# A change to a kernel

A Trainium2 kernel in raw Bass. Each change is traced through the code before it is run; then its result is given, and at the end why.

## The inputs

From the reference program:

~~~python
kernel_name = 'mk_seq_postln_d1_jaxref_r8_d91f28'
~~~

The reference program's inputs, by name, type and shape:

~~~text
L0_attn_x: float32 [8, 512, 256]
L0_attn_w_qkv: float32 [256, 768]
L0_attn_w_out: float32 [256, 256]
L0_ffn_gate_w: float32 [16, 256]
L0_ffn_gate_b: float32 [16]
L0_ffn_w1: float32 [16, 176, 256]
L0_ffn_b1: float32 [16, 176]
L0_ffn_w2: float32 [16, 256, 176]
L0_ffn_b2: float32 [16, 256]
L0_ffn_w3: float32 [16, 176, 256]
L0_ffn_b3: float32 [16, 176]
L0_ffn_ws1: float32 [352, 256]
L0_ffn_bs1: float32 [352]
L0_ffn_ws2: float32 [256, 352]
L0_ffn_bs2: float32 [256]
L0_ffn_ws3: float32 [352, 256]
L0_ffn_bs3: float32 [352]
~~~

## The kernel

This version passes the check below. Parts that the changes do not touch are left out, as marked.

~~~python
from contextlib import ExitStack
import numpy as np
import concourse.bass as bass
from concourse import mybir
P = 128
B, S, D = 8, 512, 256
HEADS, HD = 16, 16
E, H, HS, TOP_K = 16, 176, 352, 6
KD = D // P
QT = S // P
GH = 4
NG = HEADS // GH
SUBS = 8
STACK = 6 * HD
SHIFT_ROWS = 3
# ... lines 16 to 18 left out
T_ALL = B * S
# ... lines 20 to 37 left out
HT_TOK = HALF * P
# ... lines 39 to 45 left out
TWO_ONES = float(np.array([0x3F803F80], np.uint32).view(np.float32)[0])
# ... lines 47 to 51 left out
ST_BANKS, SM_BANKS = 2, 3
# ... lines 53 to 96 left out
    [2, 0, 2, 0, 1, 2, 1, 2],
]
NEXT_BATCH = ("q0", "k0", "q1", "k1", "v0", "v1")
QK = NEXT_BATCH[:4]
BATCH_BEFORE = ("t0", "t1", "p0", "p1", "x0", "x1", "r", "d")
K_BY_ACT = 1
PROLOGUE = ["q0", "k0", "q1", "k1", "v0", "v1", "m"]
EPILOGUE = list(BATCH_BEFORE)
WARM_UP, KEEP_WARM = 16, 8
SCATTERS_AT = {(0, 1): 1, (0, 4): 1, (0, 6): 1}
SCATTERS_AT.update({(1, s): 1 for s in (2, 3, 4, 5)})
SCATTERS_AT.update({(2, s): 1 for s in (0, 1, 2, 3, 6, 7)})
SCATTERS_AT.update({(3, s): 2 if s in (2, 4, 6) else 1 for s in range(SUBS)})
SCATTERS_LAST = {(0, s): 1 for s in (1, 2, 3, 4, 5, 6)}
SCATTERS_LAST.update({(1, s): 1 for s in (0, 2, 3, 4, 5)})
SCATTERS_LAST.update({(2, s): 1 for s in (0, 1, 2, 3, 6, 7)})
SCATTERS_LAST.update({(3, 0): 1, (3, 1): 1, (3, 2): 2, (3, 3): 1, (3, 4): 2})
RANK_AT = (0, 0)
SPLIT_BIAS_AT = {(1 + n // 4, 2 * (n % 4)): n for n in range(8)}
ROWS_TILE = 1
FIRST_W_AT = {(0, 4): 0, (1, 0): 1, (1, 4): 2, (2, 0): 3, (2, 6): 4, (3, 2): 5}
EPILOGUE_AT = {2: ("t0", "t1"), 4: ("p0", "p1"), 6: ("x0", "x1"), 8: ("r",), 10: ("d",)}
NORMALIZE_TILE, SOFTMAX_TILE, STORE_X1_TILE, RANK_TILE = 5, 9, 8, 10
SCATTERS_UP_TO_INVERSE = 9
TABLE_TILES = (11, 12, 14)
PADS_FROM = 14
W_ITEMS = ST + E
W_ORDER = (0, 1, 14, 2, 3, 4, 5, 6, 7, 8, 9, 10, 11, 12, 13, 15)
W_ITEM_AT = {2: 6, 4: 7, 6: 8, 9: 9, 12: 10, 14: 11, 16: 12, 18: 13, 20: 14}
W_LOAD_AT = {13: 12, 15: 13, 17: 14}
W_FRONT, W_ON_SP = max(W_ITEM_AT.values()) + 1, min(W_LOAD_AT.values())
LATE_W = W_ITEMS - W_FRONT
LATE_TURNS, END_TURNS = 2, 1
LATE_W_AT = {6 * m + 4 + half: (m, half) for m in range(LATE_W) for half in range(2)}
LATE_LOAD_AT = {6 * m: m for m in range(LATE_W)}
LATE_CHECK = 4
ON_PE = UNROLL * LATE_TURNS
BIAS_LOADS = 4
BIAS_LOAD_AT = {4 * n + 2: n for n in range(BIAS_LOADS)}
END_LOADS = BLOCKS - LAST_BLOCKS - END_TURNS * UNROLL
END_LOAD_AT = {END_LOADS + n: n for n in range(ST + 1)}
END_SPLIT_AT = {END_LOADS + 7 + 2 * i: i for i in range(ST)}
assert END_LOADS >= 4 * (T_ALL // P)
assert all((e - (E - TOP_K)) * T_ALL >= P * (UNROLL * LATE_TURNS + LATE_CHECK) for e in W_ORDER[W_FRONT - ST:])
AFTER_SCORES, AFTER_ATTEND, AFTER_ROUTER, AFTER_RANK, AFTER_TABLES, AFTER_SCATTER = 2, 5, 9, 12, 13, 15
FINAL_ORDER = (10, 0, 1, 11, 2, 3, 12, 4, 5, 13, 6, 7, 14, 8, 9, 15)
FINAL_FIRST = 2
FINAL_GROUPS = ((0, 4), (4, 8), (8, 12), (12, 14), (14, 16))
NORMALIZED_BEHIND = 6
FINAL_FROM = DVE_LOW_UP_TO = T1 + 6
SPLIT_FIRST_X1_AT = (3, 4)
CLEARED, CONSTS = 11, 14
Y_PIECES = B - 1
Y_ROWS = P * -(-(T_ALL + P) // (P * Y_PIECES))
# ... lines 151 to 154 left out
def key_of(stage, g=None):
    return [k for k in MISC if MISC[k] == stage and g in (None, k[0])][0]
def has(b, g, stage):
# ... lines 158 to 160 left out
    return not (last and (stage in NEXT_BATCH or (stage == "m" and g == NG - 1)))
MISC_FIRST = [k for k in MISC if has(0, k[0], MISC[k])]
def fill_of(n, b=1):
    return n % 2, (b - 1) * (len(MISC) // 2) + (n + 1) // 2
def fill_no(b, key):
    if isinstance(b, int) and b == 0:
        return fill_of(len(PROLOGUE) + MISC_FIRST.index(key) + 1)
    keys = list(MISC)
    if isinstance(b, int) and b == B - 1:
        keys = [k for k in keys if has(b, k[0], MISC[k])]
    return fill_of(len(PROLOGUE) + len(MISC_FIRST) + keys.index(key) + 1, b)
FILLS_BEFORE_EPILOGUE = (
    len(PROLOGUE) + len(MISC_FIRST) + (B - 2) * len(MISC) + len([k for k in MISC if has(B - 1, k[0], MISC[k])])
)
assert len(MISC) % 2 == 0
def epilogue_fill(stage):
    return fill_of(FILLS_BEFORE_EPILOGUE + EPILOGUE.index(stage) + 1)
def postln_layer(nc, xT, x, wqk, wv, wo, gw, gb, ws, we, be, b13, b2s, out):
# ... lines 179 to 190 left out
    with ctx:
        x1_d = nc.dram_tensor("x1_d", (T_ALL + P, D), fp32).ap()
        z_d = nc.dram_tensor("z_d", (T_ALL + P, D), fp32).ap()
        y_d = nc.dram_tensor("y_d", (T_ALL + P, D), fp32).ap()
# ... lines 195 to 214 left out
        stack_q, stack_k = [None, None], [None, None]
        stack_q[0] = sa("stack_q0", [P, HEADS, S], bf16)
        stack_k[0] = sa("stack_k0", [P, HEADS, S], bf16)
# ... lines 218 to 224 left out
        stack_k[1] = sa("stack_k1", [P, HEADS, S], bf16)
# ... lines 226 to 254 left out
        before = sa("before", [P, P], bf16)
# ... lines 256 to 337 left out
        ones_set = sem("ones_set")
        consts = sem("consts")
# ... lines 340 to 345 left out
        misc_free = [sem(f"misc_free{n}") for n in range(2)]
# ... lines 347 to 352 left out
        shift_step = sem("shift_step")
# ... lines 354 to 371 left out
        scattered = [sem(f"scattered{n}") for n in range(2)]
# ... lines 373 to 394 left out
        uv_tile_full = sem("uv_tile_full")
# ... lines 396 to 437 left out
        block = ctx.enter_context(nc.Block())
        PARTS3 = ((0, 0), (0, 1), (1, 0))
        LAST = B - 1
        STEPS_R = 11
        STORED = 32
        SCATTERS = QT * TOP_K
        TABLE_STEPS = 11
        RANKED = 3
        def x1T_of(hc):
            return x1T_d[hc // 2, :, :, hc % 2 * HT_TOK:hc % 2 * HT_TOK + HT_TOK]
        def raw_x1T(hc):
            if hc < HC1 + 1:
                return x1T_raw[hc % 2], x1T_loaded[hc % 2], 16 * (hc // 2 + 1)
            return x1T_late[hc - HC1 - 1], late_loaded[hc - HC1 - 1], 16
        def x1T_at(hc):
            return (X1T if hc < HC1 + 1 else X1T_END)[hc % 2]
        def weights_at(T):
            return W if T < T1 else W_END
        def rows_of(flat, hc):
            rows = flat[hc * HT_TOK:hc * HT_TOK + HT_TOK]
            return rows.rearrange("(p q) d -> p q d", q=HALF)
        def in_order(src, dst, hc):
            return (src[:].rearrange("p k (t q) -> p k q t", q=HALF), dst.rearrange("p k (q t) -> p k q t", q=HALF))
        def split_x1_of(T):
            return T // ST + 1 if T % ST == 1 and T // ST + 1 < HALVES else None
        def tokens_of(rows, t):
            return rows[t * S:t * S + S].rearrange("(q p) d -> p q d", p=P)
        def settle(eng, passed):
            eng.sem_inc(passed, 1)
        def moved(j0, k):
            return j0 + (k // UNROLL) * UNROLL, k % UNROLL
        def by_blocks(eng, body):
            for turn in range(LATE_TURNS):
                body(UNROLL * turn, turn == 0, False)
            with eng.Fori(0, BLOCKS // UNROLL - LATE_TURNS - END_TURNS) as turn:
                body(UNROLL * turn + LATE_TURNS * UNROLL, False, False)
            for turn in range(BLOCKS // UNROLL - END_TURNS, BLOCKS // UNROLL):
                body(UNROLL * turn, False, False)
            body(BLOCKS - LAST_BLOCKS, False, True)
        def adds_by_turns(eng, body):
            a_turn = 16 * (UNROLL // SUMS)
            for turn in range(LATE_TURNS):
                body(UNROLL * turn, a_turn * turn, turn == 0, False)
            with eng.Fori(0, BLOCKS // UNROLL - LATE_TURNS - END_TURNS) as turn:
                body(UNROLL * turn + LATE_TURNS * UNROLL, a_turn * turn + a_turn * LATE_TURNS, False, False)
            for turn in range(BLOCKS // UNROLL - END_TURNS, BLOCKS // UNROLL):
                body(UNROLL * turn, a_turn * turn, False, False)
            body(BLOCKS - LAST_BLOCKS, a_turn * (BLOCKS // UNROLL), False, True)
        def blocks_of(last):
            return LAST_BLOCKS if last else UNROLL
        def bank_of(T):
            return (T + (T >= T1)) % 2
        def sum_of(hc):
            return (hc + (hc >= HC1)) % 2
        @block.sync
        def _(sp):
            sp.dma_start(wqk_raw, wqk).then_inc(wqk_loaded, 16)
            sp.dma_start(xT_raw[:], xT[0]).then_inc(xT_loaded, 16)
            sp.dma_start(wv_raw, wv).then_inc(w_loaded, 16)
            sp.dma_start(wo_raw, wo).then_inc(w_loaded, 16)
            sp.dma_start(gw_raw[:], gw).then_inc(gw_loaded, 16)
            sp.dma_start(gate_b[:], gb).then_inc(gw_loaded, 16)
            def load_stack(nb, par, half):
                stacks = ((stack_q[par], Q_BLOCKS), (stack_k[par], K_BLOCKS))
                for n, part in ((0, 0), (1, 0), (0, 1), (0, 2), (1, 1), (1, 2)):
                    tile = 2 * half + n
                    if nb == 0 and tile == K_BY_ACT and part == 0:
                        continue
                    bank, count = fill_of(tile + 1) if nb == 0 else fill_no(nb - 1, key_of(QK[tile]))
                    ready, value = ((misc_free[bank], count), (part_m_done, 4 * nb + tile + 1),
                                    (part_l_done, 4 * nb + tile + 1))[part]
                    dst, blocks = stacks[n]
                    sp.wait_ge(ready, value)
                    for j in range(len(blocks)):
                        if blocks[j] == part:
                            sp.dma_start(
                                dst[j:STACK:STACK // HD, half * HEADS // 2:(half + 1) * HEADS // 2, :],
                                parts[n][part][:, half, :]).then_inc(stack_loaded[half], 16)
            def load_shift(G, par, gpar, g):
                sp.wait_ge(shift_step, 3 * G + 3)
                for j in range(SHIFT_ROWS):
                    sp.dma_start(
                        stack_q[par][STACK + j:STACK + j + 1, GH * g:GH * g + GH, :], shift_parts[gpar][j][:]
                    ).then_inc(shift_loaded, 16)
            def set_third_sum(piece):
                rows = y_d[Y_ROWS * piece:min(Y_ROWS * piece + Y_ROWS, T_ALL + P)]
                sp.dma_start(rows.rearrange("(q p) d -> p q d", p=P),
                             pad_block[:, 0:D].unsqueeze(1).to_broadcast([P, rows.shape[0] // P, D])).then_inc(y_set, 16)
            def iteration(b, par):
                last = isinstance(b, int) and b == LAST
                first = isinstance(b, int) and b == 0
                if last:
                    load_first_chunk()
                    load_w(2)
                if not last:
                    if not first:
                        sp.wait_ge(st_full, SF * NG * b)
                    load_stack(b + 1, 1 - par, 0)
                load_shift(4 * b + 1, par, 1, 1)
                if last:
                    load_w(3)
                if not last:
                    load_stack(b + 1, 1 - par, 1)
                load_shift(4 * b + 2, par, 0, 2)
                if last:
                    load_w(4)
                    load_w(5)
                if not last:
# ... lines 546 to 560 left out
            def store_x1(t, tp):
                sp.wait_ge(t_lo_done, 4 * t + 4)
                sp.dma_start(tokens_of(x1_d, t), x1p[tp][:, :, 0:D]).then_inc(x1_stored, 16)
# ... lines 564 to 575 left out
            def load_first_chunk():
# ... lines 577 to 581 left out
                sp.wait_ge(st_full, SF * NG * LAST + 1)
# ... lines 583 to 590 left out
            def store_pads():
# ... lines 592 to 594 left out
                for e in range(0, E, 4):
                    rows = nc.values_load_multi_w_load_instructions(
                        pad_rows[0:1, e:e + 4], engines=[mybir.EngineType.SP], min_val=0, max_val=UNUSED_ROW,
                        skip_runtime_bounds_check_because="an expert's rows end inside its region")[1]
                    for n, r in enumerate(rows):
                        sp.wait_ge(uv_tile_full, PADS_FROM + e + n)
# ... lines 601 to 606 left out
            def load_blocks(j0, first, last):
                rows = []
                for q in range(0, UNROLL, 4):
                    rows += nc.values_load_multi_w_load_instructions(
                        table[0:1, bass.ds(j0 + q, 4)], engines=[mybir.EngineType.SP], min_val=0,
                        max_val=UNUSED_ROW, skip_runtime_bounds_check_because="clamped to the unused row")[1]
                if first:
                    sp.wait_ge(pad_stored, 16 * (E + 1))
                    for n in range(2):
                        sp.wait_ge(scattered[n], 16 * SCATTERS * (B // 2))
                    sp.wait_ge(x1T_lo_done, HC1 + 1)
                for k in range(blocks_of(last)):
# ... lines 619 to 621 left out
                    sp.dma_start(xb[k % 4][:], xs_d[bass.ds(rows[k], P), :]).then_inc(xb_loaded[k % 4], 16)
# ... lines 623 to 643 left out
            sp.wait_ge(consts, CONSTS)
# ... lines 645 to 668 left out
        def _(pe):
            def fill(no, banks=shared):
                bank, count = no
                pe.wait_ge(misc_free[bank], count - 1)
                return banks[bank], misc_full[bank]
# ... lines 674 to 680 left out
            def scores_for_max(G, par, g, f):
                n = FILLS * G + f
                bank = n % SM_BANKS
# ... lines 684 to 687 left out
                for i, h in enumerate(heads):
                    head = GH * g + h
                    nc.tensor.matmul(sm[bank][:, i * width:(i + 1) * width],
                                     stack_q[par][0:STACK, head, qt * P:qt * P + P],
                                     stack_k[par][0:STACK, head, 0:width], start=i == 0, stop=False,
                                     skip_group_check=True)
                n_heads = len(heads)
                diagonal = sm[bank][:, 0:n_heads * width].rearrange("p (h k) -> p h k", h=n_heads)[:, :, width - P:width]
                nc.tensor.matmul(diagonal, ident_bf[:], causal[:].unsqueeze(1).to_broadcast([P, n_heads, P]),
                                 start=False, stop=True, skip_group_check=True).then_inc(sm_full, 1)
            def scores(G, par, g, s):
                for f in PROB_FILLS_OF_SUB[s]:
# ... lines 700 to 704 left out
                    for i, h in enumerate(heads):
                        head = GH * g + h
                        last = nc.tensor.matmul(st[f % ST_BANKS][:, i * width:(i + 1) * width],
                                                stack_k[par][0:STACK + SHIFT_ROWS, head, kt * P:kt * P + P],
                                                stack_q[par][0:STACK + SHIFT_ROWS, head, kt * P:S],
# ... lines 710 to 774 left out
            def misc_stage(b, g, stage, bank, tp=0):
                misc, full = bank
# ... lines 777 to 782 left out
                elif stage[0] == "t":
                    if stage == "t0":
                        pe.wait_ge(rows_used, NG * b)
# ... lines 786 to 788 left out
                elif stage[0] == "x":
                    if stage == "x0":
                        pe.wait_ge(x1_done, 2 * b)
                    transpose_rows(misc, full, x1p[tp], int(stage[1]))
# ... lines 793 to 796 left out
            def iteration(b, par):
                whole = isinstance(b, int)
                for g in range(NG):
# ... lines 800 to 804 left out
                    for s in range(SUBS):
                        stage = MISC.get((g, s))
                        for step in PE_ORDER[g][s]:
                            if step == "P":
                                scores(G, par, g, s)
                            if step in "FG" and not (whole and 4 * b + g + 2 >= NG * B):
                                if g == 2 and s == 0 and step == "F":
                                    pe.wait_ge(stack_loaded[0], 192 * (b + 2))
                                for f in fills_of(g, s)[:1] if step == "F" else fills_of(g, s)[1:]:
                                    scores_for_max(G + 2, par if g < 2 else 1 - par, (g + 2) % NG, f)
                            if step == "A" and not (whole and b == 0 and g == 0):
                                if s in ATTEND_AT:
                                    attend(G - 1, par if g else 1 - par, (g - 1) % NG, ATTEND_AT[s])
# ... lines 818 to 821 left out
                            if step == "M" and stage and has(b, g, stage):
                                misc_stage(b, g, stage, fill(fill_no(b, (g, s))), 1 - par)
# ... lines 824 to 829 left out
            for n, stage in enumerate(PROLOGUE[:-1]):
# ... lines 831 to 834 left out
            pe.wait_ge(consts, CONSTS)
            warm_up(KEEP_WARM, sm[-1])
            pe.wait_ge(stack_loaded[0], 192)
            for G in range(2):
                for f in range(FILLS):
                    scores_for_max(G, 0, G, f)
                    if (G, f) == (1, 1):
                        for bank in range(2):
                            pe.wait_ge(misc_free[bank], 3)
                        transpose_max(*fill(fill_of(len(PROLOGUE))), 0, 0)
            pe.wait_ge(ones_set, 2)
# ... lines 846 to 848 left out
            def epilogue(t):
                if t == 0:
                    for kt in (1, 2, 3):
                        attend(NG * B - 1, LAST % 2, NG - 1, kt)
                if t == ROWS_TILE:
                    transpose_out(NG * B - 1)
                for stage in EPILOGUE_AT.get(t, ()):
                    misc_stage(B, 0, stage, fill(epilogue_fill(stage), shared_late), LAST % 2)
            def shared_up(T):
# ... lines 858 to 873 left out
                last.then_inc(uv_tile_full, 1)
            def shared_down(T):
# ... lines 876 to 881 left out
                for j in range(HALF):
                    for m, (a, b) in enumerate(PARTS3):
# ... lines 884 to 942 left out
            def blocks(j0, first, last):
# ... lines 944 to 951 left out
                count = blocks_of(last)
                for k in range(count):
                    if k % 4 == 2 and k + 2 < count:
# ... lines 955 to 960 left out
                    if not (last and k >= count - 2):
# ... lines 962 to 964 left out
                for r, at in zip(two_before, ats[count - 2:count]):
                    nc.regs_mov(r, at)
            pe.wait_ge(exp_done, SF * NG * B)
# ... lines 968 to 997 left out
        def _(act):
# ... lines 999 to 1010 left out
            def split_w(i):
                e = W_ORDER[i - ST] if i >= ST else None
                if e == AFTER_SCORES:
                    act.wait_ge(st_full, SF * NG * B)
                if e == AFTER_ATTEND:
                    act.wait_ge(pv_done, 4 * NG * B)
# ... lines 1017 to 1030 left out
            def misc_stage(b, g, stage, no, misc=None):
# ... lines 1032 to 1034 left out
                bank, count = no
                act.wait_ge(misc_full[bank], count)
                if misc is None:
                    misc = shared[bank]
                if stage in QK:
# ... lines 1040 to 1047 left out
                    copy(rest[:, tile % 2, :], misc, scale).then_inc(misc_free[bank], 1)
                elif stage[0] == "v":
                    f = int(stage[1])
                    dst = values[(b + 1) % 2 if isinstance(b, int) else g][:, 2 * f:2 * f + 2, :, 0:HD]
                    copy(dst, misc.rearrange("p (q h d) -> p q h d", q=2, h=HEADS)).then_inc(misc_free[bank], 1)
                elif stage == "m":
                    G = 4 * b + (g + 1)
                    if not (isinstance(G, int) and G == 0):
                        act.wait_ge(shift_step, 3 * G)
# ... lines 1057 to 1059 left out
                    copy(shift[:], misc[0:E, 0:P], -1.0).then_inc(misc_free[bank], 1)
                elif stage[0] == "t":
# ... lines 1062 to 1064 left out
                    transposed(misc, k).then_inc(misc_free[bank], 1)
                elif stage[0] == "x":
                    k = int(stage[1])
                    act.wait_ge(t_lo_done, 4 * t + (k + 1))
                    transposed(misc, k).then_inc(misc_free[bank], 1)
# ... lines 1070 to 1080 left out
            def split_x1(hc):
                src, loaded, value = raw_x1T(hc)
                act.wait_ge(loaded, value)
                if hc >= 2 and hc != HC1 + 1:
                    act.wait_ge(uv_tile_full, ST * (hc - 1))
                raw, high = in_order(src, x1T_at(hc)[:, 0], hc)
                copy(high, raw).then_inc(x1T_hi_done, 1)
            def iteration(b, par):
                whole = isinstance(b, int)
                for g in range(NG):
                    G = 4 * b + g
                    for s in range(SUBS):
# ... lines 1093 to 1096 left out
                        if stage and has(b, g, stage):
                            misc_stage(b, 1 - par if stage[0] == "v" else g, stage, fill_no(b, (g, s)))
# ... lines 1099 to 1117 left out
            for n, stage in enumerate(PROLOGUE[:-1]):
                misc_stage(-1, 0, stage, fill_of(n + 1), PROLOGUE_BANKS[n])
                if n == K_BY_ACT:
                    bank, count = fill_of(n + 1)
                    act.wait_ge(misc_free[bank], count)
                    for j in range(len(K_BLOCKS)):
                        if K_BLOCKS[j] == 0:
                            act.dma_start(stack_k[0][j:STACK:STACK // HD, 0:HEADS // 2, :],
                                          parts[1][0][:, 0, :]).then_inc(stack_loaded[0], 16)
            split_x(1)
            misc_stage(-1, 3, "m", fill_of(len(PROLOGUE)))
# ... lines 1129 to 1131 left out
            def epilogue(t):
                if t == ROWS_TILE - 1:
                    read_attn(NG * B - 1)
# ... lines 1135 to 1137 left out
            def silu(T):
                n = bank_of(T)
                act.wait_ge(uv_tile_full, T + 1)
# ... lines 1141 to 1186 left out
            def load_biases(n):
                rows = be.rearrange("(n e) u -> n (e u)", n=BIAS_LOADS)
                size = E // BIAS_LOADS * UP
                act.dma_start(bias_tab[:, n * size:n * size + size],
                              rows[n:n + 1, :].to_broadcast([P, size])).then_inc(tab_loaded, 16)
# ... lines 1192 to 1196 left out
            def split_late_w(m, half):
                e = W_ORDER[W_FRONT - ST + m]
                if half == 0:
# ... lines 1200 to 1205 left out
                    if e == AFTER_SCATTER:
                        for n in range(2):
                            act.wait_ge(scattered[n], 16 * SCATTERS * (B // 2))
# ... lines 1209 to 1215 left out
            def blocks(j0, adds, first, last):
# ... lines 1217 to 1219 left out
                for k in range(blocks_of(last)):
                    if k in seeds and k not in experts:
# ... lines 1222 to 1225 left out
                        experts.update({group + n: r for n, r in enumerate(loaded)})
# ... lines 1227 to 1247 left out
            def normalized(m):
                i = FINAL_ORDER[m]
                act.wait_ge(fin_shift_done, [first <= m for first, _ in FINAL_GROUPS].count(True))
# ... lines 1251 to 1266 left out
            def store_x1(t, tp):
                act.wait_ge(t_lo_done, 4 * t + 4)
                act.dma_start(tokens_of(x1_d, t), x1p[tp][:, :, 0:D]).then_inc(x1_stored, 16)
# ... lines 1270 to 1321 left out
        def _(dve):
# ... lines 1323 to 1359 left out
            def misc_stage(b, tp, stage, no):
                t = b - 1
                if stage[0] == "p":
                    f = int(stage[1])
                    bank, count = no
                    dve.wait_ge(misc_full[bank], count)
                    if f == 0:
                        dve.wait_ge(xres_loaded, 16 * (t + 1))
                        if not (isinstance(t, int) and t < 2):
                            dve.wait_ge(scattered[tp], (t - tp) * (8 * SCATTERS))
                    nc.vector.tensor_tensor(x1p[tp][:, 2 * f:2 * f + 2, 0:D],
                                            banks_of(b)[bank].rearrange("p (q d) -> p q d", q=2),
                                            x_res[:, 2 * f:2 * f + 2, :], ALU.add).then_inc(misc_free[bank], 1)
            def attn_stats(b, tp, f, no):
                dve.wait_ge(misc_free[no[0]], no[1])
                layer_norm_stats(x1p[tp], f, ln_step, 4 * (b - 1))
            def banks_of(b):
                return shared_late if isinstance(b, int) and b == B else shared
            def rest_of(nb, tile, no):
                dve.wait_ge(misc_free[no[0]], no[1])
# ... lines 1380 to 1385 left out
            def split_shift(G, gpar, no, step):
                high, mid, low = shift_parts[gpar]
                if step == 0:
                    dve.wait_ge(misc_free[no[0]], no[1])
                    nc.vector.tensor_tensor(shift_rest[:], shift[:], high[:], ALU.subtract).then_inc(shift_step, 1)
                elif step == 1:
                    dve.wait_ge(shift_step, 3 * G + 1)
                    nc.vector.tensor_copy(mid[:], shift_rest[:]).then_inc(shift_step, 1)
                else:
                    dve.wait_ge(shift_step, 3 * G + 2)
                    nc.vector.tensor_tensor(low[:], shift_rest[:], mid[:], ALU.subtract).then_inc(shift_step, 1)
            def rows_recip(G):
                dve.wait_ge(rows_full, G + 1)
                rows = ov.rearrange("p (q h c) -> p q h c", q=QT, h=GH)
                nc.vector.reciprocal(recip[:], rows[:, :, :, HD]).then_inc(recip_done, 1)
            def norm_rows(G, g):
                dve.wait_ge(recip_done, G + 1)
                rows = ov.rearrange("p (q h c) -> p q h c", q=QT, h=GH)
                dst = attn[:, :, g * GH * HD:(g + 1) * GH * HD]
                nc.vector.tensor_tensor(dst.rearrange("p q (h d) -> p q h d", h=GH), rows[:, :, :, 0:HD],
                                        recip[:].unsqueeze(3).to_broadcast([P, QT, GH, HD]),
                                        ALU.mult).then_inc(rows_used, 1)
            def route(t, tp, no, part):
                base = STEPS_R * t
                if part == 0:
                    dve.wait_ge(misc_full[no[0]], no[1])
                    rows = banks_of(t + 1)[no[0]][:, 0:2 * E * QT].rearrange("p (q e) -> p q e", q=QT)
                    nc.vector.tensor_copy(logit_lo[:], rows[:, :, E:2 * E]).then_inc(router_step, 1)
                    dve.wait_ge(router_step, base + 1)
                    nc.vector.tensor_tensor(logits[:], rows[:, :, 0:E], logit_lo[:], ALU.add).then_inc(
                        misc_free[no[0]], 1)
                elif part == 1:
                    dve.wait_ge(misc_free[no[0]], no[1])
# ... lines 1419 to 1440 left out
                else:
# ... lines 1442 to 1447 left out
                    if not (isinstance(t, int) and t < 2):
                        ids = x1p[tp][:, :, ID_COL:ID_COL + 1].bitcast(i32)
                        nc.vector.tensor_scalar(ids, ids, 2 * S, None, ALU.add)
                    nc.vector.scalar_tensor_tensor(x1p[tp][:, :, D:ID_COL], marked[:, :, 0:E], TAKEN, gate[:],
# ... lines 1452 to 1454 left out
            def rank(t, tp, no):
                bank, count = no
                full = banks_of(t + 1)[bank]
                dve.wait_ge(misc_full[bank], count)
# ... lines 1459 to 1461 left out
                nc.vector.tensor_tensor(carry[:], full[:, QT * E:QT * E + E], carry[:], ALU.add).then_inc(
                    misc_free[bank], 1)
# ... lines 1464 to 1470 left out
                nc.vector.tensor_scalar(index[tp][:].rearrange("p (q k) -> p q k", q=QT), top_place[:, :, 0:TOP_K],
                                        1.0, None, ALU.subtract).then_inc(index_done, 1)
            def expert_rows(no):
                dve.wait_ge(misc_free[no[0]], no[1])
# ... lines 1475 to 1507 left out
            def iteration(b, par):
                whole = isinstance(b, int)
                for g in range(NG):
                    G = 4 * b + g
                    for s in range(SUBS):
                        shifts = has(b, g, "m") and (g, s) in SHIFT_AT
                        first_group = whole and b == 0 and g == 0
                        maxima_fills = () if whole and 4 * b + g + 2 >= NG * B else fills_of(g, s)
                        if shifts:
                            split_shift(G + 1, (g + 1) % 2, fill_no(b, key_of("m", g)), 2 * SHIFT_AT[g, s])
                        if s == NORM_AT and not first_group:
                            norm_rows(G - 1, (g - 1) % NG)
                        for f in maxima_fills[:MAXIMA_AHEAD[g][s]]:
                            maxima(G + 2, (g + 2) % NG, f, g % 2)
                        if shifts and SHIFT_AT[g, s] == 0:
                            split_shift(G + 1, (g + 1) % 2, fill_no(b, key_of("m", g)), 1)
                        if s == RECIP_AT and not first_group:
                            rows_recip(G - 1)
                        if (g, s) == RANK_AT and not (whole and b < 2):
                            rank(b - 2, par, fill_no(b - 1, key_of("d")))
                        if not (whole and b == 0):
                            if (g, s) in SUM_AT:
                                stage = f"p{SUM_AT[g, s]}"
                                misc_stage(b, 1 - par, stage, fill_no(b, key_of(stage)))
                            if (g, s) in STATS_AT:
                                f = STATS_AT[g, s]
                                attn_stats(b, 1 - par, f, fill_no(b, key_of(f"p{f}")))
# ... lines 1535 to 1538 left out
                            if (g, s) in ROUTE_AT:
                                route(b - 1, 1 - par, fill_no(b, key_of("r")), ROUTE_AT[g, s])
# ... lines 1541 to 1544 left out
                        for f in maxima_fills[MAXIMA_AHEAD[g][s]:]:
                            maxima(G + 2, (g + 2) % NG, f, g % 2)
                        if (g, s) in REST_AT and not (whole and b == LAST):
                            tile = REST_AT[g, s]
                            rest_of(b + 1, tile, fill_no(b, key_of(QK[tile])))
                        if (g, s) == LOW_X_AT and not (whole and b == LAST):
                            low_x_of(b + 2)
            def epilogue(t):
                if t == 0:
                    rank(LAST - 1, 1 - LAST % 2, fill_no(LAST, key_of("d")))
                if t == ROWS_TILE:
                    rows_recip(NG * B - 1)
                    norm_rows(NG * B - 1, NG - 1)
                stages = EPILOGUE_AT.get(t, ())
                if "p0" in stages:
                    for stage in stages:
                        misc_stage(B, LAST % 2, stage, epilogue_fill(stage))
                    for stage in stages:
                        attn_stats(B, LAST % 2, int(stage[1]), epilogue_fill(stage))
                if t == NORMALIZE_TILE:
                    dve.wait_ge(rstd_step, 2 * B)
                    for f in range(2):
                        normalize(x1p[LAST % 2], x1_done, (2 * f, 2 * f + 1))
                if "r" in stages:
                    for part in range(2):
                        route(LAST, LAST % 2, epilogue_fill("r"), part)
                if t == SOFTMAX_TILE:
                    for part in range(2, 5):
                        route(LAST, LAST % 2, epilogue_fill("r"), part)
                if t == RANK_TILE:
                    rank(LAST, LAST % 2, epilogue_fill("d"))
                if t == TABLE_TILES[0]:
                    expert_rows(epilogue_fill("d"))
                if t == TABLE_TILES[1]:
                    block_rows()
                if t == TABLE_TILES[2]:
                    block_tables()
            def ones(n):
                rows = stack_k[n][STACK:STACK + SHIFT_ROWS, :, :].rearrange("p h t -> p (h t)").bitcast(fp32)
                nc.vector.memset(rows, TWO_ONES).then_inc(ones_set, 1)
            nc.vector.memset(biased[:, :, E:E + 2], ABOVE_ALL).then_inc(cleared, 1)
            nc.vector.memset(ones_bf[:], 1.0).then_inc(warm_set, 1)
            nc.vector.memset(scan_ones[:], 1.0).then_inc(consts, 1)
            ones(0)
            for n, ((hi, lo), raw, names) in enumerate(
                    ((WQK, wqk_raw, "p k t m -> p (k t m)"), (WV, wv_raw, "p k n -> p (k n)"),
                     (WO, wo_raw, "p k n -> p (k n)"))):
                dve.wait_ge(w_hi_done, n + 1)
                nc.vector.tensor_tensor(lo[:].rearrange(names), raw, hi[:].bitcast(fp32).rearrange(names),
                                        ALU.subtract).then_inc(w_lo_done, 1)
                if n == 0:
                    dve.wait_ge(xT_hi_done, 1)
                    nc.vector.tensor_tensor(XT[1][:], xT_raw[:], XT[0][:].bitcast(fp32), ALU.subtract).then_inc(
                        xT_lo_done, 1)
            dve.wait_ge(w_hi_done, 4)
            nc.vector.tensor_tensor(GW[:, :, E:2 * E], gw_raw[:], GW[:, :, 0:E].bitcast(fp32),
                                    ALU.subtract).then_inc(w_lo_done, 1)
            ones(1)
            for tile in range(4):
                rest_of(0, tile, fill_of(tile + 1))
                dve.wait_ge(rest_done, tile + 1)
                nc.vector.tensor_copy(parts[tile % 2][1][:, tile // 2, :], rest[:, tile % 2, :]).then_inc(
                    part_m_done, 1)
            dve.wait_ge(consts, CONSTS)
            for G in range(2):
                for f in range(FILLS):
                    maxima(G, G, f, G)
                    if (G, f) == (1, 2):
                        for part in range(3):
                            split_shift(0, 0, fill_of(len(PROLOGUE)), part)
            for b in range(B):
                iteration(b, b % 2)
            def hide(T):
                n = bank_of(T)
                dve.wait_ge(gated_done, T + 1)
                nc.vector.scalar_tensor_tensor(hidden[n][:], uv_ps[n][:, HT_TOK:2 * HT_TOK],
                                               bias[:, 1, T % ST:T % ST + 1], hidden[n][:], ALU.add,
                                               ALU.mult).then_inc(hidden_done, 1)
            def low(T):
                dve.wait_ge(h_hi_done, T + 1)
                n = bank_of(T)
                nc.vector.tensor_tensor(h_lo[n][:], hidden[n][:], h_hi[n][:].bitcast(fp32),
                                        ALU.subtract).then_inc(h_lo_done, 1)
            def shared_out(hc):
                dve.wait_ge(down_done, ST * (hc + 1))
                if hc >= 2:
                    dve.wait_ge(z_stored[hc % 2], 16 * (hc // 2))
                nc.vector.tensor_tensor(z_sb[hc % 2][:], y_ps[hc % 2].rearrange("p (q d) -> p q d", q=HALF),
                                        b2_rows[:].unsqueeze(1).to_broadcast([P, HALF, D]), ALU.add).then_inc(z_done, 1)
            def low_x(j0, k, early):
                dve.wait_ge(x_hi_done, j0 + (k + 1))
                nc.vector.tensor_tensor(xb_lo[k % 2][:], xt_ps[k % 2][:, 0:D].rearrange("p (d t) -> p d t", d=KD),
                                        xb_hi[k % 2][:].bitcast(fp32), ALU.subtract).then_inc(x_lo_done, 1)
            def low_h(j0, k):
# ... lines 1639 to 1705 left out
            def low_t(stage):
                no, k = epilogue_fill(stage), int(stage[1])
                dve.wait_ge(misc_free[no[0]], no[1])
# ... lines 1709 to 1736 left out
            for T in range(T1 + 2, FINAL_FROM + HALVES):
# ... lines 1738 to 1744 left out
                for k, (_, end) in enumerate(FINAL_GROUPS):
# ... lines 1746 to 1751 left out
        def _(pool):
# ... lines 1753 to 1762 left out
            def misc_stage(b, g, stage, no):
                t = b - 1
                if stage[0] in "tx":
                    k = int(stage[1])
                    pool.wait_ge(misc_free[no[0]], no[1])
# ... lines 1768 to 1774 left out
            def inverse_std(ready, step, c):
                tiles = slice(0, QT)
                pool.wait_ge(ready, 4 * c + 4)
# ... lines 1778 to 1783 left out
            def iteration(b, par):
                whole = isinstance(b, int)
                for g in range(NG):
                    G = 4 * b + g
                    for s in range(SUBS):
# ... lines 1789 to 1793 left out
                        if stage and has(b, g, stage):
                            misc_stage(b, g, stage, fill_no(b, (g, s)))
# ... lines 1796 to 1807 left out
                if step > 0:
                    pool.wait_ge(bias_step, step)
                pool.wait_ge(mask_done, masks)
                if step == 0:
                    pool.wait_ge(bias_loaded, 48)
                    nc.gpsimd.tensor_copy(bias_parts[:], raw).then_inc(bias_step, 1)
                elif step == 1:
                    nc.gpsimd.tensor_tensor(rest_rows, raw, bias_parts[:], ALU.subtract).then_inc(bias_step, 1)
                elif step == 2:
                    nc.gpsimd.tensor_copy(bias_parts[32:64, :], bias_rest[32:64, 0:UP]).then_inc(bias_step, 1)
                elif step == 3:
                    nc.gpsimd.tensor_copy(bias_parts[64:96, :], bias_rest[64:96, 0:UP]).then_inc(bias_step, 1)
                elif step == 4:
                    nc.gpsimd.tensor_tensor(bias_raw[64:96, 0:UP], bias_rest[64:96, 0:UP], bias_parts[64:96, :],
                                            ALU.subtract).then_inc(bias_step, 1)
                elif step == 5:
                    nc.gpsimd.tensor_copy(bias_parts[64:96, :], bias_raw[64:96, 0:UP]).then_inc(bias_step, 1)
                elif step == 6:
                    nc.gpsimd.tensor_tensor(one_expert[:], ident_bf[0:BIAS_ROWS, 0:E], ident_bf[0:BIAS_ROWS, 32:32 + E],
                                            ALU.add).then_inc(bias_step, 1)
                else:
                    nc.gpsimd.tensor_tensor(one_expert[:], one_expert[:], ident_bf[0:BIAS_ROWS, 64:64 + E],
                                            ALU.add).then_inc(bias_step, 1)
            def scatter(t, tp, n):
                if n == 0:
                    pool.wait_ge(index_done, t + 1)
                    settle(pool, passed_pool)
                nc.gpsimd.indirect_dma_start(
                    out=xs_d[:, :], out_offset=bass.IndirectOffsetOnAxis(ap=index[tp][:, n:n + 1], axis=0),
                    in_=x1p[tp][:, n // TOP_K, :], in_offset=None).then_inc(scattered[tp], 16)
            nc.gpsimd.memset(ident[:], 0.0).then_inc(cleared, 1)
            nc.gpsimd.memset(ident_bf[:], 0.0).then_inc(cleared, 1)
            nc.gpsimd.memset(causal[:], 0.0).then_inc(cleared, 1)
            nc.gpsimd.memset(half_neg[:], -0.5)
            for n in range(2):
                nc.gpsimd.memset(values[n][:, :, :, HD:32], 0.0).then_inc(cleared, 1)
            nc.gpsimd.memset(before[:], 1.0).then_inc(cleared, 1)
            nc.gpsimd.memset(pad_block[:], 0.0).then_inc(cleared, 1)
            nc.gpsimd.memset(bias_raw[:], 0.0).then_inc(cleared, 1)
            for n in range(2):
                nc.gpsimd.memset(x1p[n][:, :, ID_COL:PAY], 0.0).then_inc(cleared, 1)
            pool.wait_ge(cleared, CLEARED)
            for m in (ident, ident_bf):
                nc.gpsimd.affine_select(out=m[:], in_=m[:], pattern=[[-1, P]], compare_op=ALU.not_equal, fill=1.0,
                                        base=0, channel_multiplier=1).then_inc(consts, 1)
            nc.gpsimd.affine_select(out=causal[:], in_=causal[:], pattern=[[-1, P]], compare_op=ALU.is_ge,
                                    fill=MASKED, base=0, channel_multiplier=1).then_inc(consts, 1)
            for n in range(2):
                nc.gpsimd.memset(values[n][:, :, :, HD:HD + 1], 1.0).then_inc(consts, 1)
            nc.gpsimd.affine_select(out=before[:], in_=before[:], pattern=[[1, P]], compare_op=ALU.is_gt, fill=0.0,
                                    base=0, channel_multiplier=-1).then_inc(consts, 1)
            nc.gpsimd.iota(pad_block[:, ID_COL:ID_COL + 1].bitcast(i32), pattern=[[1, 1]], base=T_ALL,
                           channel_multiplier=1).then_inc(consts, 1)
            for n in range(2):
                nc.gpsimd.iota(x1p[n][:, :, ID_COL:ID_COL + 1].bitcast(i32), pattern=[[P, QT]], base=n * S,
                               channel_multiplier=1).then_inc(consts, 1)
            nc.gpsimd.iota(carry[:], pattern=[[CAP, E]], base=1, channel_multiplier=0,
                           allow_small_or_imprecise_dtypes=True).then_inc(consts, 1)
            nc.gpsimd.iota(step[:], pattern=[[CAP, E], [P, T_ALL // P]], base=1, channel_multiplier=0,
                           allow_small_or_imprecise_dtypes=True).then_inc(consts, 1)
            nc.gpsimd.iota(block_no[:], pattern=[[P, 2]], base=0, channel_multiplier=1,
                           allow_small_or_imprecise_dtypes=True).then_inc(consts, 1)
            nc.gpsimd.iota(expert_no[:], pattern=[[1, E]], base=0, channel_multiplier=0,
                           allow_small_or_imprecise_dtypes=True).then_inc(consts, 1)
            for tile in range(4):
                last_part(0, tile)
            split_x(1)
            for b in range(B):
                iteration(b, b % 2)
            def low(T):
                pool.wait_ge(h_hi_done, T + 1)
                n = bank_of(T)
                nc.gpsimd.tensor_tensor(h_lo[n][:], hidden[n][:], h_hi[n][:].bitcast(fp32),
                                        ALU.subtract).then_inc(h_lo_done, 1)
            def bias_rows():
                pool.wait_ge(wt_lo, W_FRONT)
                for n in range(2):
                    pool.wait_ge(scattered[n], 16 * SCATTERS * (B // 2))
                for n in range(2):
                    nc.gpsimd.memset(hb[n][:, H:H + 1], 1.0).then_inc(hb_ones, 1)
                    nc.gpsimd.memset(hb[n][:, H + 1:HB], 0.0).then_inc(hb_ones, 1)
            def add_rows(j0, k, adds, early):
                pool.wait_ge(y_out, j0 + (k + 1))
                if not (early and k < SUMS):
                    pool.wait_ge(added[k % SUMS], adds + 16 * (k // SUMS))
                elif k == 0:
                    pool.wait_ge(x1_stored, STORED * (B + 1))
                    pool.wait_ge(z_set, 32)
                elif k == 1:
                    for n in range(2):
                        pool.wait_ge(z_stored[n], 16 * (HC1 // 2))
                else:
                    pool.wait_ge(y_set, 16 * Y_PIECES)
                settle(pool, passed_pool)
                nc.gpsimd.indirect_dma_start(
                    out=(x1_d, z_d, y_d)[k % SUMS][:, :], out_offset=bass.IndirectOffsetOnAxis(ap=tokens[:, k:k + 1], axis=0),
                    in_=y_sb[k % 4][:], in_offset=None, compute_op=ALU.add).then_inc(added[k % SUMS], 16)
            def blocks(j0, adds, first, last):
                for k in range(blocks_of(last)):
                    add_rows(j0, k, adds, first)
            def final_sum(m):
                i = FINAL_ORDER[m]
                pool.wait_ge(fin_loaded[i], 32)
                nc.gpsimd.tensor_tensor(fin_x[i][:], fin_x[i][:], fin_z[i][:], ALU.add).then_inc(fin_sum, 1)
            for n in range(SCATTERS):
                if n == SCATTERS_UP_TO_INVERSE:
                    inverse_std(ln_step, rstd_step, LAST)
                scatter(LAST - 1, 1 - LAST % 2, n)
            for n in range(SCATTERS):
                scatter(LAST, LAST % 2, n)
            bias_rows()
            adds_by_turns(pool, blocks)
            def final_inverse(k):
                first, end = FINAL_GROUPS[k]
                units = slice(first, end)
                pool.wait_ge(fin_var_done, k + 1)
                nc.gpsimd.tensor_tensor(fin_rstd[:, units, :], fin_var[:, units, :],
                                        half_neg[:, 0:HALF * (end - first)].rearrange("p (m q) -> p m q", q=HALF),
                                        ALU.pow).then_inc(fin_rstd_done, 1)
            for T in range(DVE_LOW_UP_TO, FINAL_FROM + HALVES):
                m = T - FINAL_FROM
                if T < T_SH:
                    low(T)
                if m == 0:
                    final_sum(0)
                    final_sum(1)
                for k, (_, end) in enumerate(FINAL_GROUPS):
                    if m == end:
                        final_inverse(k)
                if m + 2 < HALVES:
                    final_sum(m + 2)
            final_inverse(len(FINAL_GROUPS) - 1)
def laid_out(i):
    f = {k: np.asarray(v) for k, v in i.items()}
    x = f["L0_attn_x"]
# ... lines 1943 to 1948 left out
    for n, (w, bias) in enumerate((("L0_ffn_ws1", "L0_ffn_bs1"), ("L0_ffn_ws3", "L0_ffn_bs3"))):
# ... lines 1950 to 1957 left out
    for n, name in enumerate(("L0_ffn_w1", "L0_ffn_w3")):
# ... lines 1959 to 1993 left out
~~~

## The check

Each version is built for the chip and then run in the instruction-level simulator with its race detector on. The run must end, and the outputs must be finite and agree with the reference within bounds. A version can fail by a data race, a semaphore race, a deadlock, NaN or inf, wrong values, a read of memory that it has not written, or a refusal by the build. The simulator fills memory that was never written with NaN and refuses most reads of bytes that still belong to an earlier tile. The race detector takes semaphore waits and drains, with what follows from them, as order. Queue order serves between TensorE's matmuls and transposes, except in the row-tile case below; on another engine it does not order a compute instruction's write after an earlier compute instruction's read, whatever the distance. It also counts as data races, when nothing orders them, two engines on one PSUM bank and 32-partition quadrant, reads included; two matmuls from different row tiles of one tiling mode into one bank and quadrant; and two Pool instructions in which different Q7 cores both read or both write the same 16 partitions, the cores being counted from each operand's start partition. A wait on an engine's compute instruction covers its earlier compute instructions. Most reads of SBUF or PSUM bytes last written under another tensor's name are refused, padding included.

## Change 1, to the kernel above

~~~diff
--- before.py
+++ after.py
@@ -1832,6 +1832,8 @@
                 if n == 0:
                     pool.wait_ge(index_done, t + 1)
                     settle(pool, passed_pool)
+                if n >= 2:
+                    pool.wait_ge(scattered[tp], (t // 2 * SCATTERS + n - 1) * 16)
                 nc.gpsimd.indirect_dma_start(
                     out=xs_d[:, :], out_offset=bass.IndirectOffsetOnAxis(ap=index[tp][:, n:n + 1], axis=0),
                     in_=x1p[tp][:, n // TOP_K, :], in_offset=None).then_inc(scattered[tp], 16)
~~~

### Trace

1. The diff has one hunk, inside `scatter(t, tp, n)` on the Pool queue. Before each `indirect_dma_start` with `n >= 2` it adds `pool.wait_ge(scattered[tp], (t // 2 * SCATTERS + n - 1) * 16)`. It touches the semaphore pair `scattered[0]`, `scattered[1]`. No buffer, bank, shape or index of the DMA changes.

2. Constants: `QT = S // P` = 4 and `TOP_K` = 6, so `SCATTERS = QT * TOP_K` = 24. Each scatter carries `.then_inc(scattered[tp], 16)`, so one tile adds 384. `t // 2` counts the earlier tiles of the same parity: t=0 and 1 give 0, t=6 and 7 give 3, base 72 scatters = 1152.

3. Could the threshold exceed what has been issued, and hang? Before scatter n the queue has issued `t // 2 * 24 + n` scatters on that semaphore.
   - t=0, n=2: issued 2 (32), wait 16.
   - t=2, n=12: issued 36 (576), wait (24+11)*16 = 560.
   - t=7, n=23: issued 95 (1520), wait (72+22)*16 = 1504.
   The wait is always one scatter short of the total issued, so those DMAs meet it by themselves. `scatter(LAST - 1, 1 - LAST % 2, n)` uses tp=0 and `scatter(LAST, LAST % 2, n)` uses tp=1, both consistent with parity. The calls inside `iteration` are left out, but `SCATTERS_AT` sums to 3+4+6+11 = 24 and `SCATTERS_LAST` to 6+5+6+7 = 24. No hang follows from the printed counts.

4. Which increments can meet the wait? Take t=0, tp=0. Scatter 0 is issued after `index_done`; scatter 1 is issued with no wait on scatter 0, because the new line starts at `n >= 2`. Both DMAs may be in flight, both adding to `scattered[0]`. The wait before scatter 2 asks for 16. Scatter 0's full 16 meets it, but so does scatter 1's 16 if that finishes first, or a mixture of partial +1 increments from both.

5. Does anything order scatter 0's completion before scatter 1's? Both leave the Pool queue. The Trainium skill's DMA page says that two DMAs through one engine are not ordered in completion, and nothing at all orders them across the 16 engines; issue order on Pool gives only the start. The same page warns of exactly this arithmetic: with two DMAs in flight on one semaphore, a wait for an earlier one's count can pass on the later one's increments, and it asks for one semaphore per in-flight slot.

6. Middle trip: t=2, n=12. Passing 544 at n=11 needed 34 scatters' worth of increments with 35 issued. The wait at n=12 needs 560 with 36 issued, so one scatter's worth of increments may be missing, from any unfinished one. Each such wait leaves the set of satisfying increments ambiguous. The same holds at t=7, n=23: 1504 out of 1520 issued.

7. Do the existing waits on this semaphore have the same form? `dve.wait_ge(scattered[tp], (t - tp) * (8 * SCATTERS))` for t=2, tp=0 gives 384, the whole of tile 0. Tile 2's scatters wait for `index_done` at 3, which comes after that tile's x1p is written behind this wait, so no later increment is outstanding. `16 * SCATTERS * (B // 2)` = 1536 is the whole total. Both ask for everything issued so far, so only one set of increments meets them. `added[k % SUMS]` likewise waits for all earlier adds on its semaphore. The new wait is the only one printed on this pair that stops short.

8. Could the ambiguity corrupt data? The scatter reads `x1p[tp]` and `index[tp]`, neither rewritten before the full-count waits, and destination rows are distinct by rank. Nothing consumes the order that the new wait pretends to give. So values stay right, no new data access appears, and the operands are legal: an integer threshold on an existing semaphore.

9. Weighing: no deadlock, no wrong values, no new memory hazard. What remains is a wait that different increments can meet, first at t=0, n=2, with threshold 16 and two unordered 16s in flight. The check runs with the race detector on and counts this as a semaphore race. The residual doubt is whether the detector treats DMAs of one Pool queue as completing in order, which the skill denies. The forecast is a semaphore race.

Verdict before the run: it fails with a semaphore race (chance of passing: 17 in 100).

### Result

The version failed with a semaphore race.

~~~text
SemaphoreRace: Pool (I-16900) waits for semaphore $143 scattered0 >= 16, which can be met by Pool (I-16884) (incremented it to 16) and also by Pool (I-16894) (incremented it to 32): on hardware the wait may pass after either.
~~~

## Trying a fix

Steps 4 and 5 found this fault: Pool's wait for scattered0 >= 16 at n = 2 follows two unordered scatters, I-16884 and I-16894. A repair must ask for every increment issued; doing so only at even n still lets two scatters of a tile overlap.

~~~diff
--- before.py
+++ after.py
@@ -1833,6 +1833,6 @@
                     pool.wait_ge(index_done, t + 1)
                     settle(pool, passed_pool)
-                if n >= 2:
-                    pool.wait_ge(scattered[tp], (t // 2 * SCATTERS + n - 1) * 16)
+                if n >= 2 and n % 2 == 0:
+                    pool.wait_ge(scattered[tp], (t // 2 * SCATTERS + n) * 16)
                 nc.gpsimd.indirect_dma_start(
                     out=xs_d[:, :], out_offset=bass.IndirectOffsetOnAxis(ap=index[tp][:, n:n + 1], axis=0),
~~~

Before scatter n the semaphore can reach exactly (t // 2 * 24 + n) * 16: 32 at t = 0, n = 2, and 1504 at t = 7, n = 22. Each wait therefore needs every increment issued, and later ones are ordered after it. No count exceeds what was issued, so no hang is expected. The doubt is a left-out call that issues scatters in another order, or a second fault behind the first; both look unlikely. Chance of passing: 92 in 100.

The patched version passed the check.

The run confirms that the check accepts a wait for every increment issued at even n; the patched version was not run on a chip. It cures the fault. It gives up the sliding overlap: at even n, scatter n can no longer start while n - 1 is in flight. "A repair must ask for every increment issued" is too strong, since separate semaphores per slot would also do. That no call issues the scatters in another order rests on the left-out calls in `iteration`.

## Why change 1 failed

The rule is the Trainium skill's, from its DMA page: DMAs of one queue need not complete in issue order, and two in flight on one semaphore can fill each other's count.

Before the change, no printed wait on this pair used a partial count. Among other things, the printed full-count waits guard the rewriting of `x1p` and, as with `16 * SCATTERS * (B // 2)` = 1536 in `load_blocks`, the reads of `xs_d`. An early pass on a chip only lets the next scatter start, which the kernel before the change allowed without any such wait.

The trace in hindsight. The forecast was right. Steps 4 and 5 decided it and hold. Step 8's "destination rows are distinct by rank" rests partly on left-out lines of `rank`, and step 7's remark on `added` on the unprinted `UNROLL` and `SUMS`; neither bears on the verdict. The result settles step 9's doubt: the detector does not take DMAs of the Pool queue as completing in order. The patched version passes with two scatters of a tile still allowed in flight, so the number in flight was not the fault; the threshold short of the total was.

To carry over. When a change adds a wait that throttles DMAs sharing one semaphore, compare its threshold with everything issued on that semaphore so far: a threshold short of the total can be met by increments that it did not mean to count, unless each of those is ordered after the counted ones or after the wait.
